# A change to a kernel

A Trainium2 kernel in raw Bass. Each change is traced through the code before it is run; then its result is given, and at the end why.

## The inputs

The reference program's inputs, by name, type and shape:

~~~text
x: float32 [3125, 256]
src: int32 [50000]
dst: int32 [50000]
edge_weight: float32 [50000]
L0_gnn_weight1: float32 [64, 256]
L0_gnn_weight2: float32 [64, 256]
L0_gnn_gamma: float32 [256]
L0_gnn_beta: float32 [256]
L0_ffn_W_gat: float32 [256, 16]
L0_ffn_att_src: float32 [4, 4]
L0_ffn_att_dst: float32 [4, 4]
L0_ffn_b_gat: float32 [16]
L0_ffn_ln_gamma: float32 [16]
L0_ffn_ln_beta: float32 [16]
L0_ffn_W1: float32 [4, 256, 512]
L0_ffn_b1: float32 [4, 512]
L0_ffn_W2: float32 [4, 512, 256]
L0_ffn_b2: float32 [4, 256]
L0_ffn_edge_index: int32 [2, 32768]
L1_gnn_W_qkv: float32 [256, 768]
L1_gnn_b_qkv: float32 [768]
L1_gnn_W_out: float32 [256, 256]
L1_gnn_b_out: float32 [256]
L1_ffn_gate_w: float32 [256, 16]
L1_ffn_gate_b: float32 [16]
L1_ffn_w1: float32 [16, 256, 512]
L1_ffn_b1: float32 [16, 512]
L1_ffn_w2: float32 [16, 512, 256]
L1_ffn_b2: float32 [16, 256]
L1_ffn_gamma: float32 [256]
L1_ffn_beta: float32 [256]
~~~

## The kernel

This version passes the check below. Parts that the changes do not touch are left out, as marked.

~~~python
from contextlib import ExitStack
import concourse.bass as bass
from concourse import mybir
F32 = mybir.dt.float32
BF16 = mybir.dt.bfloat16
I32 = mybir.dt.int32
F16 = mybir.dt.float16
ALU = mybir.AluOpType
ACT = mybir.ActivationFunctionType
AX = mybir.AxisListType.X
P = 128
N = 3125
D = 256
NT = -(-N // P)
NP = NT * P
TAIL_ROWS = N - (NT - 1) * P
GT = 5
# ... lines 18 to 32 left out
GI = 16
NGI = NI // GI
IU = 112
NU = 4 * IU
NGU = NU // GI
UP = 8
PW = P + 2
NTAB = 4
KZ = 4
VR = 8
JS, CT, CB = 12, 2, 6
# ... lines 44 to 53 left out
class Count:
    def __init__(self, eng, sem):
        self.eng, self.sem, self.base, self.n, self.start = eng, sem, 0, 0, 0
# ... lines 57 to 65 left out
    def at(self, i, per):
# ... lines 67 to 83 left out
def kernel_body(nc, x, src, dst, edge_weight, g0_w1, g0_w2, g0_gamma, g0_beta, f0_wgat,
# ... lines 85 to 90 left out
    def dram(name, shape, dt=F32):
        return nc.dram_tensor(name, shape, dt, kind="Internal").ap()
    def phase():
# ... lines 94 to 101 left out
        def sb(name, shape, dt=F32):
            return ctx.enter_context(nc.sbuf_tensor(name + tag, shape, dt))
        def ps(name, shape, dt=F32):
            return ctx.enter_context(nc.psum_tensor(name + tag, shape, dt))
        def sem(name):
            own_sems.append(nc.alloc_semaphore(name=name + tag))
            return own_sems[-1]
        return ctx, sb, ps, sem
    def keep_sb(ctx, name, shape, dt=F32):
        return ctx.enter_context(nc.sbuf_tensor(name, shape, dt))
    ticks = {}
    def hold(eng, sem, value):
        if isinstance(value, int):
            eng.wait_ge(sem, value)
        else:
            name = str(eng.engine)
            if name not in ticks:
                ticks[name] = top.enter_context(nc.semaphore("tick_" + name.split(".")[-1]))
            eng.wait_ge(sem, value)
            eng.sem_inc(ticks[name], 1)
    with top:
        weights_in, blank = top.enter_context(nc.semaphore("weights_in")), top.enter_context(nc.semaphore("blank"))
        X = keep_sb(top, "X", [P, NT, D])
        ident = keep_sb(top, "ident", [P, P])
        ones = keep_sb(top, "ones", [P, P])
        iota_free = keep_sb(top, "iota_free", [P, P])
        iota_part = keep_sb(top, "iota_part", [P, 1])
# ... lines 129 to 131 left out
        xn_tab = dram("xn_tab", [NP, D])
# ... lines 133 to 141 left out
        kv_tab = dram("kv_tab", [NP, 2 * D])
        def start_phase():
            ctx, sb, ps, sem = phase()
# ... lines 145 to 164 left out
        def items_phase(srcI, dlI, wI, tile_row, key_rows, nbrU, dlN, tile_u, goal_rows, zeros, XN, xn_table):
            ctx, sb, ps, sem = phase()
            with ctx:
# ... lines 168 to 186 left out
                psS, psT = ps("psS", [P, 512]), ps("psT", [P, 512])
# ... lines 188 to 197 left out
                padded, e_in, iotas, chain, below_t, summed, spread_s, tiles_s, picks, items_s, keys_s, k_out = (
# ... lines 199 to 201 left out
                with nc.Block() as block:
# ... lines 203 to 224 left out
                    def _(sp):
# ... lines 226 to 238 left out
                        for n in range(2):
                            at = n * (NU * P + 1)
# ... lines 241 to 384 left out
        def norm_phase(table=None, rows_keep=None, cols_keep=None, project=None, q_keep=None, fetch=None):
            ctx, sb, ps, sem = phase()
            with ctx:
# ... lines 388 to 391 left out
                stats, rooted, chain, normed = (sem(n) for n in ("stats", "rooted", "chain", "normed"))
                stored = [sem("stored0"), sem("stored1")]
                row_at = lambda t: t if rows_keep is not None else t % (2 * GT)
                if turn:
                    turned, columns = sem("turned"), sem("columns")
                    psT = ps("psT", [P, 2, 512])
# ... lines 398 to 400 left out
                if project:
                    w_dram, PN, bias, sink = project
# ... lines 403 to 408 left out
                    if to_tables:
                        Q0 = D if q_keep is not None else 0
                        pr = sb("pr", [P, 2 * GT, PN - Q0])
# ... lines 412 to 542 left out
        def sort_start_phase(key_dram, pay_dram, key, lo, hi, carried):
# ... lines 544 to 546 left out
            with outer:
# ... lines 548 to 553 left out
                def load_block():
                    ctx, sb, ps, sem = phase()
                    with ctx:
                        raw = [sb(f"raw{n}", [P, B, P], I32) for n in range(W)]
                        rawf = [sb(f"rawf{n}", [P, B, P]) for n in range(W)]
                        psT = ps("psT", [P, 2, 512])
# ... lines 560 to 624 left out
        def gnn0_phase(srcI, dlI, wI, tile_row, key_rows, XN, tile_u, goal_rows, H, gam, bet,
                       keyC, lo, hi, carried, first, endrow, none_row, firstrow, pay_out):
            ctx, sb, ps, sem = phase()
            with ctx:
# ... lines 629 to 633 left out
                hot = sb("hot", [P, 2, GI, P])
# ... lines 635 to 639 left out
                keyB, lowB = sb("keyB", [P, 2, JS, P], F16), sb("lowB", [P, 2, JS, P], F16)
# ... lines 641 to 666 left out
                ready, chain, built, ranked, weighed, b_done, b_out, expanded, rows_out, placed = (
                    sem(n) for n in ("ready", "chain", "built", "ranked", "weighed", "b_done", "b_out", "expanded", "rows_out", "placed"))
                minus = {(1, 0), (2, 0), (3, 0), (2, 1), (3, 2), (1, 3)}
                TRIPS = NGI // 2
                U = 2 * GI
                QB = U // QT
                with nc.Block() as block:
                    @block.sync
                    def _(sp):
                        def keys(m, s, z):
                            at = bass.ds(m * GI + z * (GI // KZ), GI // KZ)
# ... lines 678 to 727 left out
                    def _(dve):
# ... lines 729 to 789 left out
                        def pairs(b, s):
# ... lines 791 to 796 left out
                            for u in range(GI):
                                at = bass.ds(m * GI + u, 1)
# ... lines 799 to 1020 left out
        def sorted_keys(block, sb, ps, sem, first, key_out, keep, pen, cont, src, lows_made):
# ... lines 1022 to 1031 left out
            lows, lows_turned = sem("lows"), sem("lows_turned")
            iotas, chain, hots, gridded, totals, summed, stepped, shifted = (
# ... lines 1034 to 1086 left out
        def gnn0_dense(H, gam, bet, first, key_out, keep, pen, cont, src, XNT, w_dram, PN, sink):
            ctx, sb, ps, sem = phase()
            with ctx:
                parts = sb("parts", [P, 2, NTAB, GT, D])
                HW = GT * P // 2
# ... lines 1092 to 1100 left out
                psA, psT = ps("psA", [P, 2, 512]), ps("psT", [P, 2, 512])
                ps1 = ps("ps1", [P, 2, 512])
                part_in = [sem("part_in0"), sem("part_in1")]
                chain, added, turned, columns, mm1, ev1, counted = (sem(n) for n in ("chain", "added", "turned", "columns", "mm1", "ev1", "counted"))
# ... lines 1105 to 1109 left out
                with nc.Block() as block:
                    lows_made, lows_out = sem("lows_made"), sem("lows_out")
# ... lines 1112 to 1127 left out
                    def _(dve):
# ... lines 1129 to 1139 left out
                        def count_columns(g):
                            for m in range(2):
                                dve.wait_ge(ev1, 2 * g + m + 1)
                                for hf in range(2):
                                    at = g * GT * P + hf * HW
# ... lines 1145 to 1300 left out
        LBN, LSL = 4, 4
# ... lines 1302 to 1305 left out
        def gat_phase(HG, XNT, b1T, cont, endrow, G):
# ... lines 1307 to 1309 left out
            C, CW = F // H, W + 1
            OB = -(-NT // 2)
            ctx, sb, ps, sem = phase()
            with ctx:
# ... lines 1314 to 1317 left out
                att_in, nulled, zeroed, scored, tabled, moved = (sem(n) for n in ("att_in", "nulled", "zeroed", "scored", "tabled", "moved"))
                hd, adst = sb("hd", [P, W]), sb("adst", [P, NJ2, H])
                wide = sb("wide", [P, NT, F])
                lowB, hotL = sb("lowB", [P, LSL, LBN, P], F16), sb("hotL", [P, 2, LBN, P])
# ... lines 1322 to 1337 left out
                args, exps, states, stored, chain = (sem(n) for n in ("args", "exps", "states", "stored", "chain"))
# ... lines 1339 to 1353 left out
                with nc.Block() as block:
# ... lines 1355 to 1554 left out
                    def _(pe):
# ... lines 1556 to 1598 left out
                        def take_others():
                            pe.wait_ge(targ, 1)
                            pe.wait_ge(rows_tw, 1)
                            for t in range(NT):
                                at = t % OB * CW
# ... lines 1604 to 1618 left out
                    def _(act):
                        def gelu(n):
                            if n >= 2:
                                act.wait_ge(rows_out, (n - 1) * GT)
                            for f in range(FC0):
                                act.wait_ge(hidden, n * FC0 + f + 1)
                                a.activation(hT[:, n % 2, f, :].rearrange("p (a c) -> p a c", a=2), psH[f % 2][:, :, 0:HN], ACT.Gelu,
                                             bias=b1T[:, n // NG * FC0 + f:n // NG * FC0 + f + 1]).then_inc(acted, 1)
# ... lines 1627 to 1630 left out
                        for n in range(STEPS):
# ... lines 1632 to 1638 left out
                            for t in range(GT):
                                act.wait_ge(rows_out, n * GT + t + 1)
                                a.copy(Ye[:, n % 2, t, :], psY[:, (n * GT + t) % 2, 0:D]).then_inc(rows_read, 1)
# ... lines 1642 to 1650 left out
                        a.activation(var[:, :], var[:, :], ACT.Sqrt, bias=eps_col[:, :], scale=1.0 / F).then_inc(rooted, 1)
# ... lines 1652 to 1654 left out
                    def _(sp):
# ... lines 1656 to 1658 left out
                        def lows(k):
                            if k >= LSL:
                                sp.wait_ge(onehots, k - LSL + 1)
                            sp.dma_start(lowB[:, k % LSL, :, :].rearrange("p j e -> p (j e)"),
                                         sort_tabs[1][(NG2 + k * LBN) * P:(NG2 + (k + 1) * LBN) * P].partition_broadcast(P)).then_inc(lowB_in[k % LSL], 16)
                        sp.dma_start(b1r[:, :], f0_b1.rearrange("e (c p) -> (e c) p", p=P)).then_inc(b1_in, 16)
                        load(0)
                        for n, dr in enumerate((f0_att_src, f0_att_dst)):
                            sp.dma_start(att[:, n, :], dr.rearrange("h e -> (h e)").partition_broadcast(P)).then_inc(att_in, 16)
# ... lines 1668 to 1672 left out
                        sp.wait_ge(scored, 1)
                        sp.dma_start(table_rows(h_tab), HG[:, :, :]).then_inc(tabled, 16)
                        for n, dr in enumerate((f0_bgat, f0_lng, f0_lnb)):
                            sp.dma_start(prm[:, n, :], dr.partition_broadcast(P)).then_inc(prm_in, 16)
# ... lines 1677 to 1679 left out
                        for n in range(STEPS):
# ... lines 1681 to 1685 left out
                            while k < min(NLU // LBN, LSL + (n + 1) * GT // LBN):
                                lows(k)
                                k += 1
                            if n == 3:
                                sp.wait_ge(moved, 16 * NT)
                                sp.dma_start(adst[:, :, :], adst_tab[0:E2, :].rearrange("(p j) w -> p j w", j=NJ2)).then_inc(adst_in, 16)
# ... lines 1692 to 1698 stand in the diff
                Y = sb("Y", [P, 2, E0, GT, D])
                b2s, gS, gT = sb("b2s", [E0, D]), sb("gS", [P, NT, E0]), sb("gT", [E0, NT, P])
                shift = sb("shift", [P, 3, GT, D])
# ... lines 1702 to 1704 left out
                wp, bb, pr = sb("wp", [P, 2, PN]), sb("bb", [P, PN]), sb("pr", [P, 2, GT, KN])
                psT, psP, psA = ps("psT", [P, 2, 512]), ps("psP", [P, 2, 1024]), ps("psA", [P, 2, 512])
# ... lines 1707 to 1710 left out
                rooted, inverse, normed, turned, columns, projected, evacuated = (
                    sem(n) for n in ("rooted", "inverse", "normed", "turned", "columns", "projected", "evacuated"))
                tiles = lambda g: range(g * GT, (g + 1) * GT)
# ... lines 1714 to 1719 stand in the diff
                        def load(g):
                            if g >= 2:
# ... lines 1722 to 1725 left out
                        sp.dma_start(b2s[:, :], f0_b2).then_inc(b2_in, 16)
                        load(1)
# ... lines 1728 to 1733 stand in the diff
                            if g + 3 < NG:
                                load(g + 3)
                            if g:
                                sp.wait_ge(evacuated, g * GT)
                                sp.dma_start(table_rows(kv)[:, (g - 1) * GT:g * GT, :], pr[:, (g - 1) % 2, :, :]).then_inc(kv_stored[(g - 1) % 2], 16)
                        sp.wait_ge(evacuated, NT)
                        sp.dma_start(table_rows(kv)[:, (NG - 1) * GT:NT, :], pr[:, (NG - 1) % 2, :, :]).then_inc(kv_stored[(NG - 1) % 2], 16)
# ... lines 1741 to 1744 left out
                    def _(dve):
                        def add_experts(g):
                            dve.wait_ge(y_in[g % 2], 16 * E0 * (g // 2 + 1))
                            for e in range(E0):
                                for t in tiles(g):
                                    if e:
                                        dve.wait_ge(weighed, (g * E0 + e - 1) * GT + t % GT + 1)
                                    v.scalar_tensor_tensor(X[:, t, :], Y[:, g % 2, e, t % GT, :], G[:, e, t:t + 1], X[:, t, :], ALU.mult, ALU.add).then_inc(weighed, 1)
# ... lines 1753 to 1766 left out
                        def evacuate(t):
                            g = t // GT
# ... lines 1769 to 1777 stand in the diff
                        dve.wait_ge(w_in, 32)
                        for g in range(NG):
# ... lines 1780 to 1797 left out
                    def _(pe):
# ... lines 1799 to 1802 left out
                        def turn_rows(g):
                            for t in tiles(g):
# ... lines 1805 to 1810 stand in the diff
                            pe.wait_ge(columns, t + 1)
                            if t >= 2:
                                pe.wait_ge(evacuated, t - 1)
                            for a0, a1, spot in ((0, D, 0), (D, PN, 512)):
                                for k in range(2):
# ... lines 1816 to 1821 stand in the diff
                                pe.wait_ge(gates_s, b - 1)
                            for t in range(4 * b, min(4 * b + 4, NT)):
                                ins = nc.tensor.transpose(psA[0:E0, b % 2, t % 4 * P:(t % 4 + 1) * P], gS[:, t, :], ident[:, :])
# ... lines 1825 to 1840 left out
                    def _(act):
                        def lay_shift(g):
                            for t in tiles(g):
# ... lines 1844 to 1846 left out
                                a.copy(shift[:, g % 3, t % GT, :], psA[:, t % 2, 0:D]).then_inc(shifted, 1)
                        def root(g):
                            act.wait_ge(stats, (g + 1) * GT)
                            a.activation(sd[:, group(g)], mv[:, group(g), 1], ACT.Sqrt, bias=eps_col[:, :]).then_inc(rooted, 1)
                        def lay_rows(g):
                            for t in tiles(g):
# ... lines 1853 to 1855 left out
                                a.copy(xt[:, g % 2, :, t % GT * P:(t % GT + 1) * P], psT[:, t % 2, 0:D].rearrange("p (k c) -> p k c", k=2)).then_inc(columns, 1)
                        for b in range(GB):
                            act.wait_ge(gates_t, b + 1)
                            t1 = min(4 * b + 4, NT)
                            a.copy(gT[:, 4 * b:t1, :].rearrange("e t p -> e (t p)"), psA[0:E0, b % 2, 0:(t1 - 4 * b) * P]).then_inc(gates_s, 1)
# ... lines 1861 to 1870 left out
        def gate_phase(SC, E, G, chosen=None, weight=None):
            ctx, sb, ps, sem = phase()
            with ctx:
# ... lines 1874 to 1876 left out
                arg, exped, chain = sem("arg"), sem("exped"), sem("chain")
# ... lines 1878 to 1914 left out
        def dispatch_phase(chosen, token_of, place_of, block_expert, b1T):
            E, KB = E3, MAX_BLOCKS
            HB = 2 * GT
            ctx, sb, ps, sem = phase()
            with ctx:
# ... lines 1920 to 1929 left out
                chain, marked, summed, hots, joined = (sem(n) for n in ("chain", "marked", "summed", "hots", "joined"))
# ... lines 1931 to 1934 left out
                with nc.Block() as block:
# ... lines 1936 to 1956 left out
                    def _(dve):
# ... lines 1958 to 1994 left out
                        for g in range(NG):
                            if g >= 2:
                                dve.wait_ge(joined, g - 1)
                            at = slice(g * HB, (g + 1) * HB)
# ... lines 1999 to 2014 left out
        def sparse_experts_phase(block_expert, token_of, place_of, W1r, W2r, b1T):
            KB, S = MAX_BLOCKS, SLOTS
            PASSES = KB // S
            ctx, sb, ps, sem = phase()
# ... lines 2019 to 2140 left out
        def combine_phase(weight):
            ctx, sb, ps, sem = phase()
            with ctx:
# ... lines 2144 to 2153 left out
                with nc.Block() as block:
# ... lines 2155 to 2174 left out
                    def _(dve):
# ... lines 2176 to 2191 left out
                        def scale(g):
# ... lines 2193 to 2212 left out
                    def _(act):
                        for g in range(NG):
                            act.wait_ge(stats, (g + 1) * GT)
                            a.activation(sd[:, group(g)], mv[:, group(g), 1], ACT.Sqrt, bias=eps_col[:, :]).then_inc(rooted, 1)
                            act.wait_ge(offset, g + 1)
                            for t in tiles(g):
                                a.activation(Y[:, t, :], Y[:, t, :], ACT.Identity, bias=back[:, t:t + 1], scale=rs[:, t:t + 1]).then_inc(normed, 1)
        def attention_phase(nbrU, dlN, tile_u, Qs, acc):
# ... lines 2221 to 2223 left out
            QU = 4
            HP, RING, LAG = GI // QU, 2 * GI // QU, 5
            TRIPS = NGU // 2
            AW = H * C1
            ctx, sb, ps, sem = phase()
# ... lines 2229 to 2235 stand in the diff
                low, high = sb("low", [1, H, GI + 1]), sb("high", [1, H, GI + 1])
                Cf, Cb, turned, colS = sb("Cf", [1, H, GI + 1]), sb("Cb", [1, H, GI + 1]), sb("turned", [1, 2, GI, H]), sb("colS", [P, 2])
                fac, diag, star, facS = sb("fac", [H, 1]), sb("diag", [H, H]), sb("star", [H, 2, P]), sb("facS", [P, H])
# ... lines 2239 to 2248 stand in the diff
                starred = sem("starred")
                def began(b, off):
                    return not isinstance(b, int) or RING * b + off >= 0
                def later(n, least):
                    return not isinstance(n, int) or n >= least
                with nc.Block() as block:
                    @block.gpsimd
                    def _(pool):
                        def body(b):
                            for s in range(2):
                                if not zero(b):
                                    hold(pool, weighed, RING * (b - 1) + HP * s + 1)
                                nc.gpsimd.tensor_copy(iS[:, s, :], nbrU[:, bass.ds((2 * b + s) * GI, GI)]).then_inc(staged, 1)
                                hold(pool, staged, 2 * b + s + 1)
                                for j in range(HP):
                                    k = HP * s + j
                                    if j and not zero(b):
                                        hold(pool, weighed, RING * (b - 1) + k + 1)
                                    q = RING * b + k
                                    if zero(b) and k >= 3:
                                        pool.wait_ge(q_read, k - 2)
                                    for u in range(QU * j, QU * j + QU):
                                        if not zero(b) and u % QU == 1:
                                            hold(pool, q_read, q - 1)
                                        if not zero(b) and u % QU == 2:
                                            hold(pool, added, 2 * (q - LAG - 3) + 1)
                                        pool.indirect_dma_start(out=KV[:, s, u, :], out_offset=None, in_=kv_tab,
                                                                in_offset=bass.IndirectOffsetOnAxis(ap=iS[:, s, u:u + 1], axis=0)).then_inc(kv_in[k], 16)
# ... lines 2277 to 2282 stand in the diff
                                if not zero(b):
                                    hold(sp, args, 2 * (g - 1))
# ... lines 2285 to 2290 stand in the diff
                        c = Count(dve, chain)
                        flat = lambda t: t.rearrange("p h i -> p (h i)")
                        c.inc(v.memset(high[:, :, GI:GI + 1], -BIG))
# ... lines 2294 to 2296 left out
                        def products(b, k):
                            s, u, q = k // HP, k % HP * QU, RING * b + k
                            hold(dve, kv_in[k], 16 * QU * (b + 1))
                            hold(dve, expanded, q + 1)
                            v.tensor_tensor(KV[:, s, u:u + QU, 0:D], KV[:, s, u:u + QU, 0:D], psQ[:, k % 2, :].rearrange("p (x d) -> p x d", d=D),
                                            ALU.mult).then_inc(q_read, 1)
                        def scores(b, k):
                            s, u, q = k // HP, k % HP * QU, RING * b + k
                            hold(dve, q_read, q + 1)
                            v.tensor_reduce(S[:, s, u:u + QU, :], KV[:, s, u:u + QU, 0:D].rearrange("p x (h c) -> p x h c", c=DH), AX, ALU.add).then_inc(scored, 1)
                        def unit_ends(b, k):
# ... lines 2308 to 2310 left out
                            v.tensor_tensor_scan(F[:, :], pen[:, o, 0:P], psM[:, 0:P], -BIG, ALU.add, ALU.max).then_inc(ends, 1)
                            v.tensor_tensor_scan(R[:, ::-1], pen[:, o, 1:P + 1][:, ::-1], psM[:, 0:P][:, ::-1], -BIG, ALU.add, ALU.max).then_inc(ends, 1)
# ... lines 2313 to 2328 left out
                        def maxima(b, k):
# ... lines 2330 to 2339 left out
                            v.tensor_tensor(A[:, :], psM[:, 0:P], M[:, :], ALU.subtract).then_inc(args, 1)
# ... lines 2341 to 2354 left out
                        def add(b, k, x, t):
# ... lines 2356 to 2361 left out
                            v.tensor_tensor(row(acc, t), row(acc, t), psO[:, x, 0:AW], ALU.add).then_inc(added, 1)
                        def weigh(b, k):
                            slot = (k - LAG) % RING
                            s, u = slot // HP, slot % HP * QU
                            hold(dve, exd, 2 * b + (k - LAG) // HP + 1)
                            v.tensor_tensor(msg[:, k % 2, :, :, 0:DH], KV[:, s, u:u + QU, D:2 * D].rearrange("p x (h c) -> p x h c", c=DH),
                                            ex[:, s, u:u + QU, :].unsqueeze(3).broadcast_to([P, QU, H, DH]), ALU.mult).then_inc(weighed, 1)
# ... lines 2369 to 2398 left out
                        def body(b):
# ... lines 2400 to 2402 left out
                            if c.n < PER:
                                dve.sem_inc(chain, PER - c.n)
                                c.n = PER
                        loop(dve, TRIPS, body)
                        c.end(TRIPS)
                        for k in range(LAG + 1):
                            step(TRIPS, k, False)
                        dve.wait_ge(added, NU // 2)
                        heads = acc[:, :, :].rearrange("p t (h c) -> p (t h) c", c=C1)
                        c.seq(v.tensor_scalar(den[:, :], heads[:, :, DH], 1e-30, None, ALU.max))
                        c.seq(v.reciprocal(den[:, :], den[:, :]))
# ... lines 2414 to 2427 stand in the diff
                            if later(q, 2):
                                hold(pe, q_read, q - 1)
                            for x in range(QU):
                                if x % 2 == 0:
                                    t = pe.value_load(tile_u[0:1, bass.ds(QU * q + x, 1)], min_val=0, max_val=NT - 1)
                                ins = nc.tensor.matmul(psQ[:, (k + 1) % 2, x * D:(x + 1) * D], hotT[:, (k + 1) % 2, x * P:(x + 1) * P],
                                                       Qs[:, bass.ds(t, 1), :].rearrange("p a d -> p (a d)"), start=True, stop=True)
# ... lines 2435 to 2440 stand in the diff
                                if x % 2 == 0 and later(q, 1):
                                    hold(pe, added, 2 * (q - 1) + x // 2 + 1)
                                ins = nc.tensor.matmul(psO[:, x // 2, 0:AW], hot[:, QU * slot + x, :], msg[:, (k - 1) % 2, x, :, :].rearrange("p h c -> p (h c)"),
# ... lines 2444 to 2446 left out
                        def step(b, k, new=True):
                            j, past = k % HP, began(b, k - HP) and (new or k < HP)
                            g, o = 2 * b + k // HP, 1 - k // HP
                            if past and j == 0:
                                hold(pe, scored, RING * b + k)
# ... lines 2452 to 2459 stand in the diff
                                hold(pe, ends, 2 * g)
                                nc.tensor.matmul(psM[0:1, P:2 * P], F[:, P - 1:P], ident[:, :], start=True, stop=True)
                                nc.tensor.matmul(psM[0:1, 2 * P:3 * P], R[:, 0:1], ident[:, :], start=True, stop=True).then_inc(rowed, 1)
                            if past and j == 1:
                                hold(pe, exps, g)
                                nc.tensor.matmul(psM[:, 3 * P + 4:3 * P + 4 + H], star[:, 1, :], ident[0:H, 0:H], start=True, stop=False)
                                nc.tensor.matmul(psM[:, 3 * P + 4:3 * P + 4 + H], star[:, 0, :], diag[:, :], start=False, stop=True)
                                nc.tensor.transpose(psM[:, P:2 * P], E[:, :], ident[:, :]).then_inc(backs, 1)
                            if new:
                                expand(b, k)
                            if past and j == 0:
                                hold(pe, carried, 2 * g)
                                for n in range(2):
# ... lines 2473 to 2479 stand in the diff
                                step(b, k)
                        loop(pe, TRIPS, body)
                        for k in range(LAG + 1):
                            step(TRIPS, k, False)
                    @block.scalar
# ... lines 2485 to 2502 stand in the diff
                            a.activation(star[:, 1, :], iota_free[0:H, :], ACT.Square, bias=pen[0:H, o, PW - 1:PW]).then_inc(starred, 1)
                            hold(act, starred, 2 * (2 * b + k // HP) - 1)
                            a.activation(star[:, 0, :], star[:, 1, :], ACT.Relu, bias=ones[0:H, 0:1], scale=-1.0).then_inc(starred, 1)
                            hold(act, starred, 2 * (2 * b + k // HP))
                            a.activation(star[:, 1, :], star[:, 0, :], ACT.Identity, bias=ones[0:H, 0:1], scale=-1.0)
                        def exponents(b, k):
                            g = 2 * b + k // HP
                            hold(act, args, 2 * g)
                            a.activation(E[:, :], A[:, :], ACT.Exp, scale=SCALE)
                            a.activation(fac[:, :], fac[:, :], ACT.Exp, scale=SCALE).then_inc(fac_out, 1)
                            hold(act, fac_out, g)
                            a.mul(diag[:, :], ident[0:H, 0:H], fac[:, 0:1]).then_inc(exps, 1)
                        def lay_exponents(b, k):
# ... lines 2516 to 2522 left out
                            a.copy(ex[:, o, :, :].rearrange("p i h -> p (i h)"), psM[:, P:2 * P]).then_inc(exd, 1)
                        def sums(b, k):
                            q, slot = RING * b + k - LAG, (k - LAG) % RING
                            s, u = slot // HP, slot % HP * QU
                            hold(act, exd, 2 * b + (k - LAG) // HP + 1)
                            if later(q, 2):
                                hold(act, outs, 2 * (q - 1))
                            a.copy(msg[:, k % 2, :, :, DH], ex[:, s, u:u + QU, :]).then_inc(dens, 1)
                        def step(b, k, new=True):
                            j, past = k % HP, began(b, k - HP) and (new or k < HP)
                            summing = began(b, k - LAG)
                            if summing and j != 1:
                                sums(b, k)
                            if new:
# ... lines 2537 to 2551 stand in the diff
                        loop(act, TRIPS, body)
                        for k in range(LAG):
                            step(TRIPS, k, False)
        def out_phase(agg):
            H, DH = 8, 32
            ctx, sb, ps, sem = phase()
            with ctx:
# ... lines 2559 to 2561 left out
                psT, psO = ps("psT", [P, 2, 512]), ps("psO", [P, 2, 512])
                w_in, summed, turned, columns, done, added, chain = (sem(n) for n in ("w_in", "summed", "turned", "columns", "done", "added", "chain"))
                with nc.Block() as block:
                    @block.sync
                    def _(sp):
                        sp.dma_start(wo[:, :, :], g1_wout.rearrange("(k p) n -> p k n", p=P)).then_inc(w_in, 16)
                        sp.dma_start(bo[:, :], g1_bout.partition_broadcast(P)).then_inc(w_in, 16)
                        sp.dma_start(XNR[:, :, :], table_rows(xn_tab)).then_inc(w_in, 16)
                    @block.vector
                    def _(dve):
                        dve.wait_ge(w_in, 48)
                        def body(g):
# ... lines 2574 to 2579 left out
                            for s in range(GT):
                                t = g * GT + s
                                v.tensor_tensor(row(X, t), row(X, t), bo[:, :], ALU.add).then_inc(chain, 1)
                            for s in range(GT):
# ... lines 2584 to 2586 left out
                                v.tensor_tensor(row(X, t), row(X, t), psO[:, s % 2, 0:D], ALU.add).then_inc(added, 1)
                        loop(dve, NG, body)
                    @block.tensor
                    def _(pe):
                        pe.wait_ge(w_in, 48)
                        def body(g):
                            for s in range(GT):
# ... lines 2594 to 2597 left out
                                nc.tensor.transpose(psT[:, s % 2, P:D], u[:, s, P:D], ident[:, :]).then_inc(turned, 1)
# ... lines 2599 to 2607 left out
                    def _(act):
                        def body(g):
                            for s in range(GT):
# ... lines 2611 to 2613 left out
                                a.copy(ut[:, :, s, :], psT[:, s % 2, 0:D].rearrange("p (k c) -> p k c", k=2)).then_inc(columns, 1)
# ... lines 2615 to 2617 left out
        with i_ctx:
            nbrU = keep_sb(i_ctx, "nbrU", [P, NU], I32)
            dlN = keep_sb(i_ctx, "dlN", [P, NU + UP])
            tile_u = keep_sb(i_ctx, "tile_u", [P, NU + UP], I32)
            f_ctx = ExitStack()
            with f_ctx:
                G0 = keep_sb(f_ctx, "G0", [P, E0, NT])
# ... lines 2625 to 2632 left out
                with h_ctx:
# ... lines 2634 to 2637 left out
                    with g_ctx:
# ... lines 2639 to 2643 left out
                        items_phase(srcI, dlI, wI, tile_row, key_rows, nbrU, dlN, tile_u, goal_rows, zeros, XN, xn_tab)
# ... lines 2645 to 2651 left out
                    gnn0_dense(H0, gam0, bet0, firstC, dst2, keep2, pen2, cont2, src2, XNT0, f0_wgat, 16, HG[:, :, 8:24])
                    gat_phase(HG, XNT0, b1T0, cont2, end2, G0)
                agg1 = keep_sb(f_ctx, "agg1", [P, NT, D + 8])
# ... lines 2655 to 2661 stand in the diff
        with e_ctx:
            weight1 = keep_sb(e_ctx, "weight1", [P, 2, NT])
            w_ctx = ExitStack()
# ... lines 2665 to 2685 left out
def kernel(**inputs):
# ... lines 2687 to 2692 left out
    for name in _INS:
        arr = _np.ascontiguousarray(inputs[name])
        arrays[f"in_{name}_dram"] = arr
        args.append(nc.dram_tensor(f"in_{name}_dram", arr.shape, _mybir.dt.from_np(arr.dtype), kind="ExternalInput").ap())
# ... lines 2697 to 2700 left out
~~~

## The check

Each version is built for the chip and then run in the instruction-level simulator with its race detector on. The run must end, and the outputs must be finite and agree with the reference within bounds. A version can fail by a data race, a semaphore race, a deadlock, NaN or inf, wrong values, a read of memory that it has not written, or a refusal by the build. The simulator fills memory that was never written with NaN and refuses most reads of bytes that still belong to an earlier tile. The race detector takes semaphore waits and drains, with what follows from them, as order. Queue order serves between TensorE's matmuls and transposes, except in the row-tile case below; on another engine it does not order a compute instruction's write after an earlier compute instruction's read, whatever the distance. It also counts as data races, when nothing orders them, two engines on one PSUM bank and 32-partition quadrant, reads included; two matmuls from different row tiles of one tiling mode into one bank and quadrant; and two Pool instructions in which different Q7 cores both read or both write the same 16 partitions, the cores being counted from each operand's start partition. A wait on an engine's compute instruction covers its earlier compute instructions. Most reads of SBUF or PSUM bytes last written under another tensor's name are refused, padding included.

## Change 1, to the kernel above

~~~diff
--- before.py
+++ after.py
@@ -1692,7 +1692,9 @@
                         assert k == NLU // LBN
                         for n in range(2):
                             sp.wait_ge(y_stored[n], 16 * (STEPS // 2))
-        def add_experts_phase(G, table, w_dram, bias, kv, Qs):
+        IUN, LPAD = NU // 4, 2 * GI
+        low_tab = dram("low_tab", [(NU + LPAD) * P], F16)
+        def add_experts_phase(G, table, w_dram, bias, kv, Qs, dlN):
             ctx, sb, ps, sem = phase()
             with ctx:
                 PN, KN = 3 * D, 2 * D
@@ -1714,6 +1716,8 @@
                 group = lambda g: slice(g * GT, (g + 1) * GT)
                 GB = -(-NT // 4)
                 PIECE = E0 + 3
+                low16 = pr[0:IUN, 1, 0, 0:D].bitcast(F16)
+                lows_t, lows, lows_out = sem("lows_t"), sem("lows"), sem("lows_out")
                 with nc.Block() as block:
                     @block.sync
                     def _(sp):
@@ -1728,6 +1732,9 @@
                         sp.dma_start(wp[:, :, :], w_dram.rearrange("(k p) n -> p k n", p=P)).then_inc(w_in, 16)
                         sp.dma_start(bb[:, :], bias.partition_broadcast(P)).then_inc(w_in, 16)
                         load(2)
+                        sp.wait_ge(lows, 1)
+                        sp.dma_start(low_tab[0:NU * P].rearrange("(k p e) -> p k e", p=IUN, e=P), low16.rearrange("p (k e) -> p k e", e=P)).then_inc(lows_out, 16)
+                        sp.dma_start(low_tab[NU * P:(NU + LPAD) * P].rearrange("(p e) -> p e", e=4 * P), low16[0:LPAD // 4, :]).then_inc(lows_out, 16)
                         for g in range(NG):
                             sp.wait_ge(normed, (g + 1) * GT)
                             sp.dma_start(table_rows(table)[:, g * GT:(g + 1) * GT, :], xn[:, g % 2, :, :]).then_inc(stored[g % 2], 16)
@@ -1769,9 +1776,13 @@
                             dve.wait_ge(projected, t + 1)
                             if g >= 2 and t == g * GT:
                                 dve.wait_ge(kv_stored[g % 2], 16 * (g // 2))
+                            elif g == 1 and t == g * GT:
+                                dve.wait_ge(lows_out, 32)
                             v.tensor_tensor(Qs[:, t, :], psP[:, t % 2, 0:D], bb[:, 0:D], ALU.add)
                             v.tensor_tensor(pr[:, g % 2, t % GT, :], psP[:, t % 2, 512:512 + KN], bb[:, D:PN], ALU.add).then_inc(evacuated, 1)
                         v.tensor_copy(gS[:, :, :], G[:, :, :].rearrange("p e t -> p t e")).then_inc(gates, 1)
+                        dve.wait_ge(lows_t, 1)
+                        v.tensor_scalar(low16, psT[0:IUN, 0, :], -2.0 * P, 2.0 * P, ALU.max, ALU.min).then_inc(lows, 1)
                         for g in range(2):
                             for _ in add_experts(g):
                                 pass
@@ -1805,6 +1816,8 @@
                                 pe.wait_ge(normed, t + 1)
                                 if t >= 2:
                                     pe.wait_ge(columns, t - 1)
+                                elif t == 0:
+                                    pe.wait_ge(lows, 1)
                                 nc.tensor.transpose(psT[:, t % 2, 0:P], xn[:, g % 2, t % GT, 0:P], ident[:, :])
                                 nc.tensor.transpose(psT[:, t % 2, P:D], xn[:, g % 2, t % GT, P:D], ident[:, :]).then_inc(turned, 1)
                         def project(t):
@@ -1816,6 +1829,9 @@
                                     ins = nc.tensor.matmul(psP[:, t % 2, spot:spot + a1 - a0], xt[:, t // GT % 2, k, t % GT * P:(t % GT + 1) * P], wp[:, k, a0:a1],
                                                            start=(k == 0), stop=(k == 1))
                             ins.then_inc(projected, 1)
+                        for b in range(4):
+                            ins = nc.tensor.transpose(psT[0:IUN, 0, b * P:(b + 1) * P], dlN[:, b * IUN:(b + 1) * IUN], ident[:, :])
+                        ins.then_inc(lows_t, 1)
                         pe.wait_ge(gates, 1)
                         for b in range(GB):
                             if b >= 2:
@@ -2229,7 +2245,8 @@
             with ctx:
                 KV = sb("KV", [P, 2, GI, 2 * D])
                 hot, hotT = sb("hot", [P, RING * QU, P]), sb("hotT", [P, 2, QU * P])
-                away = sb("away", [P, QU, P])
+                away, awayT, lowB = sb("away", [P, QU, P]), sb("awayT", [P, QU * P]), sb("lowB", [P, 2, HP, QU * P], F16)
+                low_in = [sem("low_in0"), sem("low_in1")]
                 S, ex = sb("S", [P, 2, GI, H]), sb("ex", [P, 2, GI, H])
                 pen, gate = sb("pen", [P, 2, PW]), sb("gate", [1, 2, 2, H, GI + 1])
                 F, R, M, A, E = (sb(n, [P, P]) for n in ("F", "R", "M", "A", "E"))
@@ -2239,10 +2256,10 @@
                 msg = sb("msg", [P, 2, QU, H, C1])
                 iS = sb("iS", [P, 2, GI], I32)
                 den = sb("den", [P, NT * H])
-                psQ, psT, psO, psM = ps("psQ", [P, 2, QU * D]), ps("psT", [P, 512]), ps("psO", [P, 2, 512]), ps("psM", [P, 512])
+                psQ, psO, psM = ps("psQ", [P, 2, QU * D]), ps("psO", [P, 2, 512]), ps("psM", [P, 512])
                 kv_in, pen_in = [sem(f"kv_in{k}") for k in range(RING)], [sem(f"pen_in{k}") for k in range(2)]
-                staged, chain, squared, hots, quads, evac, expanded, q_read, scored = (
-                    sem(n) for n in ("staged", "chain", "squared", "hots", "quads", "evac", "expanded", "q_read", "scored"))
+                staged, chain, squared, hots, evac, expanded, q_read, scored = (
+                    sem(n) for n in ("staged", "chain", "squared", "hots", "evac", "expanded", "q_read", "scored"))
                 rows_s, ends, rowed, carried, cols_s, args, fac_out, exps, backs, exd = (
                     sem(n) for n in ("rows_s", "ends", "rowed", "carried", "cols_s", "args", "fac_out", "exps", "backs", "exd"))
                 weighed, dens, outs, added, rescaled = (sem(n) for n in ("weighed", "dens", "outs", "added", "rescaled"))
@@ -2277,6 +2294,10 @@
                         loop(pool, TRIPS, body)
                     @block.sync
                     def _(sp):
+                        def lows(g, s):
+                            sp.dma_start(lowB[:, s, :, :].rearrange("p j e -> p (j e)"), low_tab[bass.ds(g * GI * P, GI * P)].partition_broadcast(P)).then_inc(low_in[s], 16)
+                        for s in range(2):
+                            lows(s, s)
                         def body(b):
                             for s in range(2):
                                 g = 2 * b + s
@@ -2285,6 +2306,8 @@
                                     hold(sp, starred, 2 * (g - 2) + 1)
                                 sp.dma_start(pen[:, s, :], pen_tab[bass.ds(g, 1), :, :].rearrange("a p w -> p (a w)")).then_inc(pen_in[s], 16)
                                 sp.dma_start(gate[:, s, :, :, :].rearrange("p n h i -> p (n h i)"), gate_tab[bass.ds(g, 1), :]).then_inc(pen_in[s], 16)
+                                hold(sp, evac, HP * (g + 1))
+                                lows(g + 2, s)
                         loop(sp, TRIPS, body)
                     @block.vector
                     def _(dve):
@@ -2414,14 +2437,6 @@
                         c.seq(v.tensor_tensor(heads[:, :, 0:DH], heads[:, :, 0:DH], den[:, :].unsqueeze(2).broadcast_to([P, NT * H, DH]), ALU.mult))
                     @block.tensor
                     def _(pe):
-                        def turn_hots(b, k):
-                            n, at = RING * b + k + 1, (k + 1) % RING * QU
-                            hold(pe, hots, n + 1)
-                            if later(n, 1):
-                                hold(pe, evac, n)
-                            for x in range(QU):
-                                ins = nc.tensor.transpose(psT[:, x * P:(x + 1) * P], hot[:, at + x, :], ident[:, :])
-                            ins.then_inc(quads, 1)
                         def expand(b, k):
                             q = RING * b + k + 1
                             hold(pe, evac, q + 1)
@@ -2435,6 +2450,7 @@
                             ins.then_inc(expanded, 1)
                         def out(b, k):
                             q, slot = RING * b + k - LAG - 1, (k - LAG - 1) % RING
+                            hold(pe, hots, q + 1)
                             hold(pe, weighed, q + 1)
                             hold(pe, dens, q + 1)
                             for x in range(QU):
@@ -2452,8 +2468,6 @@
                                 if later(g, 2):
                                     hold(pe, exd, g - 1)
                                 nc.tensor.transpose(psM[:, 0:P], S[:, o, :, :].rearrange("p i h -> p (i h)"), ident[:, :]).then_inc(rows_s, 1)
-                            if new:
-                                turn_hots(b, k)
                             if began(b, k - LAG - 1):
                                 out(b, k)
                             if past and j == 0:
@@ -2473,7 +2487,6 @@
                                     ins = nc.tensor.matmul(psM[:, 3 * P + n:3 * P + n + 1], turned[0:1, n, :, :].rearrange("p i h -> p (i h)"), ones[0:1, 0:1],
                                                            start=True, stop=True)
                                 ins.then_inc(cols_s, 1)
-                        turn_hots(0, -1)
                         expand(0, -1)
                         def body(b):
                             for k in range(RING):
@@ -2485,18 +2498,23 @@
                     def _(act):
                         def one_hots(b, k):
                             n, at = RING * b + k + 1, (k + 1) % RING * QU
+                            slot, nth = (k + 1) // HP % 2, (n // RING if isinstance(n, int) else b + (k + 1) // RING) + 1
+                            hold(act, low_in[slot], 16 * nth)
+                            if later(n, 1):
+                                hold(act, evac, n)
+                            a.activation(awayT[:, :], lowB[:, slot, (k + 1) % HP, :], ACT.Square, bias=iota_part[:, 0:1]).then_inc(squared, 1)
+                            if later(n, 1):
+                                hold(act, hots, n)
                             if later(n, RING):
                                 hold(act, outs, 2 * (n - RING) + 2)
                             for x in range(QU):
                                 a.activation(away[:, x, :], iota_free[:, :], ACT.Square, bias=dlN[:, bass.ds(QU * n + x, 1)]).then_inc(squared, 1)
-                            hold(act, squared, QU * (n + 1))
-                            a.activation(hot[:, at:at + QU, :], away[:, :, :], ACT.Relu, bias=ones[:, 0:1], scale=-1.0).then_inc(hots, 1)
-                        def lay_hots(b, k):
-                            n = RING * b + k + 1
-                            hold(act, quads, n + 1)
+                            hold(act, squared, (QU + 1) * n + 1)
                             if later(n, 2):
                                 hold(act, expanded, n - 1)
-                            a.copy(hotT[:, (k + 1) % 2, :], psT[:, :]).then_inc(evac, 1)
+                            a.activation(hotT[:, (k + 1) % 2, :], awayT[:, :], ACT.Relu, bias=ones[:, 0:1], scale=-1.0).then_inc(evac, 1)
+                            hold(act, squared, (QU + 1) * (n + 1))
+                            a.activation(hot[:, at:at + QU, :], away[:, :, :], ACT.Relu, bias=ones[:, 0:1], scale=-1.0).then_inc(hots, 1)
                         def cut_node(b, k):
                             o = 1 - k // HP
                             hold(act, pen_in[o], 32 * (b if o else b + 1))
@@ -2537,15 +2555,12 @@
                                 one_hots(b, k)
                             if past and j == 0:
                                 cut_node(b, k)
-                            if new:
-                                lay_hots(b, k)
                             if past and j == 1:
                                 exponents(b, k)
                                 lay_exponents(b, k)
                             if summing and j == 1:
                                 sums(b, k)
                         one_hots(0, -1)
-                        lay_hots(0, -1)
                         def body(b):
                             for k in range(RING):
                                 step(b, k)
@@ -2655,7 +2670,7 @@
                 q_ctx = ExitStack()
                 with q_ctx:
                     Qs = keep_sb(q_ctx, "Qs", [P, NT, D])
-                    add_experts_phase(G0, xn_tab, g1_wqkv, g1_bqkv, kv_tab, Qs)
+                    add_experts_phase(G0, xn_tab, g1_wqkv, g1_bqkv, kv_tab, Qs, dlN)
                     attention_phase(nbrU, dlN, tile_u, Qs, agg1)
                 out_phase(agg1)
         e_ctx = ExitStack()
~~~

### Trace

1. The diff, in order.
- A new DRAM table `low_tab`, (448+32)·128 = 61440 F16. `add_experts_phase` gains `dlN`.
- `low16` is a view of `pr[0:112, 1, 0, 0:256]`, with new semaphores `lows_t`, `lows`, `lows_out`.
- Sync in that phase: two stores into `low_tab`.
- DVE in that phase: a clamp from `psT` bank 0 to `low16`, and a `lows_out` wait in `evacuate`.
- PE in that phase: four transposes into `psT` bank 0, and a `lows` wait at t = 0.
- Attention tensors: `awayT`, `lowB`, `low_in[2]` are added; `psT` and `quads` go.
- Attention sync: two first `lows` loads, then one per group.
- Attention PE: `turn_hots` goes, and `out` gains a `hots` wait.
- Attention ACT: `lay_hots` goes, and `one_hots` makes `hotT` from `lowB`.
- The call passes `dlN`.

2. Shapes of the table. `dlN[:, b*112:(b+1)*112]` is [128, 112], and its transpose is [112, 128] at columns b·128. Four fill 512 fp32, one 2 KiB bank. `low16` is 256 fp32 = 512 F16 on 112 partitions. The store maps (k·112+p)·128+e to `low16[p, k*128+e]`, which is `dlN[e, u]` with u = k·112+p. The pad is 4096 elements, 8 rows of 512, matching `low16[0:8, :]`. Every byte of `low_tab` is written.

3. Does the clamp lose values? Integers up to 256 are exact in F16. A clamped -256 plus an iota of at most 127 stays far from zero, so the Relu gives 0, as before. DVE reads PSUM and writes SBUF here, which the Trainium skill's PSUM page allows.

4. Is `psT` safe in `add_experts_phase`? PE transposes, then `lows_t`; DVE waits `lows_t` 1, reads, then increments `lows`. `turn_rows` at t = 0 waits `lows` 1 before rewriting bank 0, and t = 1 follows it. The gate transposes between use `psA`. Closed.

5. Is `low16` overwritten too soon? `pr` slot 1 is next written by `evacuate(5)`, g = 1, which waits `lows_out` 32, the sum of both stores. Evacuations 0 to 4 touch slot 0. That wait also completes the table before the next phase reads it.

6. Could this phase lock? DVE needs `lows_t`, and PE issues those transposes before `wait_ge(gates, 1)`. DVE then proceeds to the experts. Sync does `load(2)` first; its printed head is `if g >= 2`, and any release of Y it needs comes from DVE after `lows`. Then `lows` 1 is already met. No cycle.

7. Attention `one_hots` indices. At n = 0, slot 0, j = 0, `nth` 1. At n = 4 (b = 0, k = 3), slot 1, `nth` 1. At n = 8 (k = 7), slot 8//4 % 2 = 0, `nth` 2. For symbolic b, `b + (k+1)//RING + 1` gives the same. Partition p of `awayT` is (iota_part[p] + dlN[e,u])², the transpose of `away`.

8. ACT hazards. `squared` rises 5 per n: `awayT` makes 5n+1, and the hold before `hotT` is 5n+1. The hold before `hot` is 5(n+1). Rewriting `awayT` waits `evac` n, and rewriting `away` waits `hots` n. `hotT` slot n%2 was last read by expand n-2, covered by `expanded` n-1. `hot` reuse waits `outs` 2(n-8)+2, as before.

9. The removed `turn_hots` carried PE's `hots` wait. `out` now has `hold(pe, hots, q + 1)` before reading `hot`, and `expand` keeps `evac` q+1. Its banks go with `psT`, so PSUM is 4+2+1 banks.

10. Does moving the `expanded` hold earlier lock? At ACT step i, n = i+1; expand n-2 is issued in PE step i-2, and the older `outs` hold needs out i-7, from PE step i-1. PE step i-1 needs `evac` of n-1, from ACT step i-1. No cycle.

11. Sync loads. At g, `hold(sp, evac, HP * (g + 1))` means n = 0..4g+3 have finished with slot s, so `lows(g + 2, s)` may overwrite it. First trip: g = 0 waits 4, loads group 2 into slot 0. Middle, g = 13: waits 56, loads group 15 into slot 1. That load is needed at n = 60, several steps later. Last, g = 27: waits 112, loads group 29 into slot 1; its end offset is 30·2048 = 61440, in bounds.

12. Is each load awaited? Slot 0 gets groups 0, 2, …, 28: 15 loads, 240. `one_hots` at n = 112 (b = 13, k = 7) waits 16·15 = 240 on slot 0. Slot 1 gets groups 1, 3, …, 29: also 15 loads, 240. The last slot 1 wait is for n = 108..111, `nth` 14, value 224. The tail `step(TRIPS, k, False)` has `new` false and makes no one-hots. So nothing waits for `low_in[1]` to reach 240.

13. Does another line close that DMA? In the sync body, `loop(sp, TRIPS, body)` is directly followed by `@block.vector`, with no lines left out, so no wait follows on that queue. Transitive order from other engines cannot help, since none consumes group 29. The Trainium skill's DMA page says that only the completion semaphore's full increment shows that data has landed; SP's drain is about SP, and the transfer runs on the SDMA engines.

14. What meets it? `sem` appends to `own_sems`, phase-owned semaphores; the cleanup in lines 94 to 101 is left out. If it clears or reuses `low_in[1]`, the last increment is unordered with that. Also, later phases allocate new SBUF tensors after `lowB` is freed, and writes to any that lie on its bytes would be unordered with the DMA's write. The semaphore end comes before the next phase's tensors.

15. Space: `lowB` adds 8192 B and `awayT` 2048 B per partition; the total cannot be formed from the printed lines.

16. Weighing. Table, indices and the one-hot chains close. The remaining fault is present on every schedule: group 29's prefetch is issued and never awaited before the phase ends. It is expected to show first as an increment of `low_in[1]` unordered with that semaphore's clear at the phase's end, and otherwise as a data race over the freed `lowB` bytes. The uncertainty lies in the unprinted phase cleanup, which might order outstanding DMAs.

Verdict before the run: it fails with a semaphore race (chance of passing: 32 in 100).

### Result

The version failed with a semaphore race.

~~~text
SemaphoreRace: Pool (I-14734) clears semaphore 103:low_in1_9 from 240 to 0 but is not ordered after these increments of it, which may then land after it:
  SP (I-11775) (incremented it to 240)
~~~

## Trying a fix

Steps 12 to 14 found this. SP (I-11775) is the slot 1 load of group 29, the fifteenth, which raises `low_in[1]`, printed as `low_in1_9`, to 240; ACT waits only to 224, so Pool (I-14734) clears it unordered.

~~~diff
--- before.py
+++ after.py
@@ -2310,4 +2310,5 @@
                                 lows(g + 2, s)
                         loop(sp, TRIPS, body)
+                        sp.wait_ge(low_in[1], 16 * (TRIPS + 1))
                     @block.vector
                     def _(dve):
~~~

`TRIPS` is 14, so SP waits for 16·15 = 240, the full count of all slot 1 loads, before it leaves the block. That orders the last increment and the write to `lowB` before the phase's end. Slot 0 already has ACT's wait for 240 at n = 112. The wait adds no memory and depends on no other engine after the loop. A later fault that the first report hid is the remaining risk, and a small one. Chance of passing: 90 in 100.

The patched version passed the check.

The run confirms that one wait on `low_in[1]` orders the last increment before the clear, and that no later fault was hidden; the patched version was not run on a chip. The patch cures the fault, since SP waits for the real landing of group 29. It gives up only the freedom to end SP's part with that load in flight. Slot 0 needs no such wait, as ACT already waits for its full count. Leaving out the load of group 29, which no engine reads, would be another mend; it was not run.

## Why change 1 failed

The message's rule decides the case: an increment must be ordered before the clear of its semaphore. The DMA page of the Trainium skill agrees that only the full completion increment shows that a DMA has landed.

Before the change this phase had no `lowB` and no `low_in`: `hotT` came from `psT`. Its sync loop loaded `pen` for group g itself, not for g + 2, and `cut_node` waits for every one of those loads, the last in the tail.

A chip has the same missing order: a late landing could increment a cleared semaphore or write freed `lowB` bytes. The version was not run on a chip, so how often that would happen there is not known.

The trace in hindsight. The forecast was right, and by the real cause. Steps 12 and 13 decided it, and they hold. The result settles the doubt in steps 14 and 16: the cleanup, whose lines are left out, clears on Pool and does not order the outstanding DMA. Step 14's second hazard, group 29's write over freed `lowB`, is closed in the patched version by the same wait. Step 3's integers rest on left-out lines that fill `dlN`, step 6 on the left-out body of `load`; the patched version bears both out in the simulator.

To carry over. When a prefetch ring that loads ahead is added to a phase that clears its semaphores at the end, count the loads on each slot's semaphore against the largest value any engine waits for, since a final prefetch that nobody consumes must be left out or have its completion ordered before the clear, here by a wait for the full count.
